# A change to a kernel

A Trainium2 kernel in raw Bass. Each change is traced through the code before it is run; then its result is given, and at the end why.

## The inputs

The reference program's inputs, by name, type and shape:

~~~text
x: float32 [8, 128, 128]
ctx_1024: float32 [8, 128, 128]
L0_attn_wq: float32 [1024, 128]
L0_attn_wk: float32 [1024, 128]
L0_attn_wv: float32 [1024, 128]
L0_attn_wo: float32 [128, 1024]
L0_xattn_Wq: float32 [128, 128]
L0_xattn_bq: float32 [128]
L0_xattn_Wk: float32 [128, 128]
L0_xattn_bk: float32 [128]
L0_xattn_Wv: float32 [128, 128]
L0_xattn_bv: float32 [128]
L0_ffn_Wg: float32 [128, 8]
L0_ffn_bg: float32 [8]
L0_ffn_We: float32 [128, 128]
L0_ffn_be: float32 [128]
L1_attn_W_attn: float32 [128, 384]
L1_attn_b_attn: float32 [384]
L1_attn_W_proj: float32 [128, 128]
L1_attn_b_proj: float32 [128]
L1_xattn_Wq: float32 [128, 128]
L1_xattn_Wk: float32 [128, 128]
L1_xattn_Wv: float32 [128, 128]
L1_ffn_w_gate: float32 [512, 128]
L1_ffn_w_up: float32 [512, 128]
L1_ffn_w_down: float32 [128, 512]
~~~

## The kernel

This version passes the check below. Parts that the changes do not touch are left out, as marked.

~~~python
from contextlib import ExitStack
import concourse.bass as bass
from concourse import mybir
ALU = mybir.AluOpType
ACT = mybir.ActivationFunctionType
F32 = mybir.dt.float32
F32R = mybir.dt.float32r
F16 = mybir.dt.float16
BF16 = mybir.dt.bfloat16
I32 = mybir.dt.int32
AX_X = mybir.AxisListType.X
P = 128
NB = 8
NTOK = NB * P
H = 16
DH0 = 64
G = 8
DH1 = 8
INNER = 512
NE = 8
NPAIR = NB // 2
TP = 2 * P
HP = 2 * H
QP = HP // 4
VW = 96
NPROJ = 12
SLOTS_PT = 3
N = (3, 3, 2, 4, 4)
B0 = (0, 3, 6, 0, 4)
LAST = tuple(b + n - 1 for b, n in zip(B0, N))
MIDS, LATES = (0, 1, 2), (3, 4)
GROUP = tuple(g for g in MIDS for _ in range(N[g]))
ON_POOL = (0, 3)
NQ = NPAIR * QP
AHEAD = 5
TICKS0 = NQ + 3
T1 = NQ
GAP = 2
SCALE0 = DH0 ** -0.5
SCALE1 = DH1 ** -0.5
SCALEX = P ** -0.5
EPS = 1e-5
MAGIC = 1.5 * 2.0 ** 23
RSQRT_BITS = 0x5F3759DF
MASKED = -1e30
NW = INNER * P
def decoder(nc, x_tok, x_T, ctx_T, wq0, wk0, wv0, wo0, xwq0, xbq0, xwk0, xbk0, xwv0, xbv0,
            wge, bge, wqk1, bqk1, wv1, bv1, wp1, bp1, xwq1, xwq1s, xwk1, xwk1s, xwv1,
            wgu, wdn, rot, decay, out):
    k_piece = nc.dram_tensor("k_piece", [2, P, NTOK], F16, kind="Internal").ap()
    q_piece = nc.dram_tensor("q_piece", [2, P, NTOK], F16, kind="Internal").ap()
    with ExitStack() as ctx:
        def sb(name, shape, dt=F32):
            return ctx.enter_context(nc.sbuf_tensor(name, shape, dt))
        def sem(name):
            return ctx.enter_context(nc.semaphore(name))
        PS = ctx.enter_context(nc.psum_tensor("PS", [P, 8, 512], F32))
        xt = sb("xt", [P, NB, P])
        xT = sb("xT", [P, NTOK])
        cT = sb("cT", [P, NTOK])
        w0 = sb("w0", [P, 3, 1024])
        w0h = sb("w0h", [P, 3, 1024], F32R)
        w0l = sb("w0l", [P, 3, 1024], F32R)
        wo = sb("wo", [P, G, P])
        xh = sb("xh", [P, NTOK], F32R)
        xl = sb("xl", [P, NTOK], F32R)
        arena = sb("arena", [P, 32768], F16)
        VN = sb("VN", [P, 2048])
        V = sb("V", [P, 2, HP, VW])
        PT = sb("PT", [P, SLOTS_PT, 512])
        On = sb("On", [P, HP, DH0])
        OT = sb("OT", [P, 2, G, P])
        En = sb("En", [P, H, P], F16)
        rowmax = sb("rowmax", [P, P])
        MR = sb("MR", [P, 2, P], F16)
        ident = sb("ident", [P, P])
        ident_b = sb("ident_b", [P, P], BF16)
        maskq = sb("maskq", [P, P], BF16)
        maskk = sb("maskk", [P, P], BF16)
        res = sb("res", [P, NB, P])
        stats = sb("stats", [P, NB, 6])
        mv = sb("mv", [P, NB, 2])
        rstd = sb("rstd", [P, NB])
        shift = sb("shift", [P, NB])
        nwt = sb("nwt", [P, 3, NB])
        rec = sb("rec", [P, 2, H])
        wx0 = sb("wx0", [P, 3, P])
        bx0 = sb("bx0", [P, 2])
        bvx0 = sb("bvx0", [P, P])
        wge_s = sb("wge_s", [P, P + NE])
        bge_s = sb("bge_s", [P, P + NE])
        w1 = sb("w1", [P, 3, P])
        b1 = sb("b1", [P, 2])
        bv1_s = sb("bv1_s", [P, P])
        wp1_s = sb("wp1_s", [P, P])
        bp1_s = sb("bp1_s", [P, P])
        wx1 = sb("wx1", [P, 5, P])
        rot_s = sb("rot_s", [P, 4, P])
        decay_s = sb("decay_s", [P, P])
        wgu_s = sb("wgu_s", [P, 2 * INNER])
        wdn_s = sb("wdn_s", [P, INNER])
        wabs = sb("wabs", [P, 4])
        wscl = sb("wscl", [P, 8])
        ones = sb("ones", [P, P])
        hs = sb("hs", [P, 4, 4])
        sm8 = sb("sm8", [P, 8, NB])
        lgt = sb("lgt", [P, NB, NE])
        def part(i, n=4096):
            return arena[:, i * n:(i + 1) * n]
        def flat(x):
            return x.rearrange("p a b -> p (a b)")
        QA = [part(0), part(3)]
        QB = [part(1), part(4)]
        KA = [part(2), part(5)]
        w0f, Vf, af = flat(w0[:]), V[:].rearrange("p a n c -> p (a n c)"), arena[:].bitcast(F32)
        ab = arena[:].bitcast(BF16)
        tB = w0f[:, 0:NTOK]
        mA, mC, kx0, vx0 = (w0f[:, NTOK + i * 512:NTOK + (i + 1) * 512] for i in range(4))
        stacks = [arena[:, 0:12288], arena[:, 12288:24576], Vf[:, 0:4096].bitcast(F16)]
        Kst, Qst = ([st.rearrange("p (i n t) -> p i n t", i=2, n=H)[:, i] for st in stacks] for i in range(2))
        VE = [af[:, 12288 + B0[g] * H * 32:12288 + (B0[g] + N[g]) * H * 32]
              for g in MIDS]
        o1 = Vf[:, 4096:5120].rearrange("p (i c) -> p i c", i=2)
        On1, OnT1 = Vf[:, 5120:5120 + P], Vf[:, 5120 + P:5120 + 2 * P]
        VNh = VN[:].bitcast(F16)
        kph, kpl, qph, qpl = (VNh[:, i * NTOK:(i + 1) * NTOK] for i in range(4))
        def two(first, offset, n, where=af):
            return dict(zip(LATES, (where[:, x + first:x + first + n] for x in (0, offset))))
        def ring(both):
            return {g: x.rearrange("p (i c) -> p i c", i=2) for g, x in both.items()}
        lA, lC, lD, lE = (dict(zip(LATES, (x, Vf[:, i * 512:(i + 1) * 512])))
                          for i, x in enumerate((mA, mC, kx0, vx0)))
        kx1, vx1, x5r = (two(i * 512, 6144, 512) for i in range(3))
        hb, th = (ring(two(1536 + i * 1024, 6144, 1024)) for i in range(2))
        x5q, x5T = (two(7168 + i * 512, 12288, 512, ab) for i in range(2))
        hi, hT = (ring(two(8192 + i * 1024, 12288, 1024, ab)) for i in range(2))
        LBANKS = {3: (5, 6, 7), 4: (4, 0, 1)}
        def gate_bank(b):
            return 6 if b < B0[-1] else 2 * (b % 2)
        def down_bank(b):
            return LBANKS[LATES[b >= B0[-1]]][0]
        wob = flat(wo[:]).bitcast(BF16)
        wgu_i, wdn_i = wob[:, 0:2 * INNER], wob[:, 2 * INNER:3 * INNER]
        def head(buf, n):
            return buf[:, n * P:(n + 1) * P]
        def by_column(buf, i):
            v = buf.rearrange("p (n a g t) -> p a g n t", a=2, g=G, t=8)
            return v[:, :, 2 * (i % 4):2 * (i % 4) + 2, :, :]
        def bank(i):
            return PS[:, i, :]
        named = {}
        def s(name):
            if name not in named:
                named[name] = sem(name)
            return named[name]
        qk_in = [sem("qk_in0"), sem("qk_in1")]
        pj_free = [sem("pj_free0"), sem("pj_free1")]
        s1_free = [sem(f"s1_free{i}") for i in range(3)]
        block = ctx.enter_context(nc.Block())
        PJ = ((0, 1, 2), (3, 4, 5), (6, 7), (8, 9), (10, 11), (12, 13), (14, 15, 16), (17, 18, 19))
        def next_projection(t, k):
            banks = PJ[t % QP]
            return ((t // QP + 1, banks[k]),) if t < NQ - QP and k < len(banks) else ()
        def quad_bank(Q):
            return 3 if Q in (1, 3) else 2
        def z_max(b):
            return 4 * b - 3 if b else 0
        def z_out(o):
            return 4 * (o // 2) + 2 + o % 2 - (o // 2 == NB - 1)
        def z_y(b):
            return 4 * b + 4 - (b == NB - 1)
        def u1(b):
            return 4 * b + (GAP if b >= B0[-1] else 0)
        TICKS = {}
        def plan(kind, g, t, k, places, ffn_from=(0, 0)):
            F = 12 + 2 * N[g]
            steps = {"mid": (0, 2, 3, 4, 5, 6, 7, 8, 9, 11, 12, 13, 14, 15, 17, 18, 19, 20, 21),
                     "late": (0, 2, 3, 4, 6, 7, 9, 10, 11, *range(12, F + 1), F + 1, F + 3)}[kind]
            roots = {"mid": (0, 9, 15), "late": (0, 7, F + 1)}[kind]
            for i in steps:
                if kind == "late" and i == 12:
                    t, k = max((t, k), ffn_from)
                TICKS.setdefault((t, places[k]), []).append((kind, g, i))
                skip = 1 + (WAITS[kind] if i in roots and g in ON_POOL else 0)
                if t >= TICKS0:
                    skip += SLACK[kind].get(i, 0)
                t, k = t + (k + skip) // len(places), (k + skip) % len(places)
            return t, k
        WAITS = {"mid": 3, "late": 6}
        SLACK = {"mid": {}, "late": {10: 3}}
        at = plan("mid", 0, 4 * LAST[0] + 6, 1, (0, 2))
        at = plan("mid", 1, *max((at[0] + 1, 0), (4 * LAST[1] + 7, 0)), (0, 1, 2))
        at = plan("mid", 2, *max((at[0] + 1, 0), (4 * LAST[2] + 7, 0)), (0, 1))
        at = plan("late", 3, *max(at, (T1 + u1(LAST[3]) + 13, 0)), (0, 1))
        at = max(at, plan("late", 4, T1 + u1(LAST[4]) + 13, 0, (0, 1), at))
        TICKS1 = at[0] + 1 - T1
        q_use, k_use = {}, {}
        for u in range(TICKS1):
            for uses, at in ((q_use, 0), (k_use, 5)):
                for b in range(NB):
                    if 0 <= u - at - u1(b) < 4:
                        uses[b, u - at - u1(b)] = len(q_use) + len(k_use)
        def v_there(p, q):
            return (pj_free[q % 2], 10 * (p - 1) + (NPROJ + q) // 2 + 1) if p else (s("v_in"), q + 1)
        @block.sync
        def _(sp):
            sp.dma_start(xT[:], x_T).then_inc(s("ld_x"), 16)
            for name, i, w in (("ld_wk", 0, wk0), ("ld_wq", 1, wq0), ("ld_wv", 2, wv0)):
                for j in range(2):
                    cols = slice(j * 512, (j + 1) * 512)
                    sp.dma_start(w0[:, i, cols], w[:, cols]).then_inc(s(name + str(j)), 16)
            sp.dma_start(wo[:], wo0).then_inc(s("ld_wo"), 16)
            sp.dma_start(xt[:], x_tok).then_inc(s("ld_wo"), 16)
            sp.dma_start(cT[:], ctx_T).then_inc(s("ld_ctx"), 16)
            for dst, src in ((wx0[:, 0, :], xwq0), (wx0[:, 1, :], xwk0), (wx0[:, 2, :], xwv0),
                             (bx0[:, 0:1], xbq0), (bx0[:, 1:2], xbk0),
                             (wx1[:, 0, :], xwq1), (wx1[:, 1, :], xwq1s), (wx1[:, 2, :], xwk1),
                             (wx1[:, 3, :], xwk1s), (wx1[:, 4, :], xwv1),
                             (rot_s[:], rot)):
                sp.dma_start(dst, src).then_inc(s("ld_ctx"), 16)
            sp.dma_start(wgu_s[:], wgu).then_inc(s("ld_late"), 16)
            sp.dma_start(wdn_s[:], wdn).then_inc(s("ld_late"), 16)
            for dst, src in ((bvx0[:], xbv0.partition_broadcast(P)), (wge_s[:], wge),
                             (bge_s[:], bge.partition_broadcast(P)),
                             (w1[:, 0:2, :], wqk1), (w1[:, 2, :], wv1), (b1[:], bqk1),
                             (bv1_s[:], bv1.partition_broadcast(P)), (wp1_s[:], wp1),
                             (bp1_s[:], bp1.partition_broadcast(P)), (decay_s[:], decay)):
                sp.dma_start(dst, src).then_inc(s("ld_mid"), 16)
            for p in range(NPAIR):
                b = p % 2
                lower = (pj_free[1], 10 * (p - 1) + 4) if p else (s("qk_lo"), 8)
                for (split, count), dst in (((s("qk_hi"), 8 * p + 8), QA), (lower, QB)):
                    sp.wait_ge(split, count)
                    sp.dma_start(dst[b][64:P, :], dst[b][0:64, :]).then_inc(qk_in[b], 16)
            for h in MIDS:
                cols = slice(B0[h] * P, (B0[h] + N[h]) * P)
                sp.wait_ge(s(f"stack_zero{h}"), 1)
                for x, hi_, lo_, piece, stack, order in (("k", kph, kpl, k_piece, Kst[h], (0, 0, 1, 1)),
                                                         ("q", qph, qpl, q_piece, Qst[h], (0, 1, 0, 1))):
                    for i, src in enumerate((hi_, lo_)):
                        sp.wait_ge(s(f"{x}p_{('hi', 'lo')[i]}{h}"), 1)
                        sp.dma_start(piece[i][:, cols], src[:, cols]).then_inc(s(f"{x}_out{h}"), 16)
                    sp.wait_ge(s(f"{x}_out{h}"), 32)
                    for row, i in enumerate(order):
                        sp.dma_start(stack[8 * row:8 * row + 8, :, :],
                                     piece[i].rearrange("(n d) t -> d n t", d=DH1)[:, :, cols])\
                            .then_inc(s(f"stack_in{h}"), 16)
            for b in range(NB):
                g = LATES[b >= B0[-1]]
                sp.wait_ge(s(f"xn{g}"), 2 * N[g] + b - B0[g] + 1)
                sp.dma_start(out[b], xt[:, b, :]).then_inc(s("out_sem"), 16)
            sp.wait_ge(s("out_sem"), 16 * NB)
        def tok(x, n=4):
            return x[:, 0:n * P].rearrange("p (b d) -> p b d", b=n)
        def tokens(x, g):
            return x[:, B0[g] * P:(B0[g] + N[g]) * P]
        def batches(x, g):
            return x[:, B0[g]:B0[g] + N[g]]
        def part_of(x, g):
            return x[:, 0:N[g] * P]
        @block.gpsimd
        def _(pool):
            step = [0]
            ts, tt = nc.gpsimd.tensor_scalar, nc.gpsimd.tensor_tensor
            def link(ins):
                step[0] += 1
                ins.then_inc(s("pool_step"), 1)
                pool.wait_ge(s("pool_step"), step[0])
            pool.memset(ident[:], 0.0)
            link(pool.memset(ident_b[:], 0.0))
            for m in (ident, ident_b):
                m = pool.affine_select(out=m[:], in_=m[:], compare_op=ALU.not_equal, fill=1.0,
                                       base=0, pattern=[[-1, P]], channel_multiplier=1)
            m.then_inc(s("ident_set"), 1)
            link(pool.memset(V[:, :, :, DH0:VW], 0.0))
            pool.memset(V[:, :, :, DH0:DH0 + 1], 1.0).then_inc(s("v_ones"), 1)
            pool.memset(En[:], 0.0)
            link(pool.memset(MR[:], 0.0))
            link(pool.affine_select(out=En[:], in_=En[:], compare_op=ALU.not_equal, fill=1.0,
                                    base=0, pattern=[[-1, H], [0, P]], channel_multiplier=1))
            pool.affine_select(out=En[:], in_=En[:], compare_op=ALU.not_equal, fill=1.0,
                               base=-32, pattern=[[-1, H], [0, P]], channel_multiplier=1)\
                .then_inc(s("setup"), 1)
            pool.memset(maskq[:], 0.0)
            pool.memset(maskk[:], 0.0)
# ... lines 286 to 295 left out
            def rsqrt(g, k):
                if g not in ON_POOL:
                    return
                v, y, e = (nwt[:, i, B0[g]:B0[g] + N[g]] for i in range(3))
# ... lines 300 to 311 left out
            def add_bias(g, k, bias, event):
                pool.wait_ge(s(f"xn{g}"), N[g] * (k + 1))
                tt(tok(tokens(tB, g), N[g]), batches(xt, g), bias.unsqueeze(1).broadcast_to([P, N[g], P]), ALU.add)\
                    .then_inc(s(event), 1)
            def ternary(n):
                src, dst = ((wgu_s[:, 0:INNER], wgu_i[:, 0:INNER]),
                            (wgu_s[:, INNER:2 * INNER], wgu_i[:, INNER:2 * INNER]), (wdn_s[:], wdn_i[:]))[n]
                link(ts(src, src, wscl[:, 4 + n:5 + n], MAGIC, ALU.mult, ALU.add))
                link(ts(src, src, MAGIC + 1.0, MAGIC - 1.0, ALU.min, ALU.max))
                ts(dst, src, MAGIC, None, ALU.subtract).then_inc(s("w_int"), 1)
            def zero(g):
                pool.wait_ge(*((s("sk_done"), 24), (s("sk_done"), NQ), (s("pv_done"), NQ))[g])
                x = (af[:, 0:6144], af[:, 6144:12288], Vf[:, 0:4096])[g]
                pool.memset(x, 0.0).then_inc(s(f"stack_zero{g}"), 1)
            def mid(g, i):
                if i == 0:
                    rsqrt(g, 0)
# ... lines 329 to 346 left out
                if i == 19 and g == 2:
                    ternary(2)
            def late(g, i):
                if i == 0:
                    rsqrt(g, 0)
                    pool.wait_ge(s("k1_mul"), g - 2)
                    tt(part_of(kx1[g], g), part_of(lD[g], g), part_of(lC[g], g), ALU.add).then_inc(s("k1_rot"), 1)
                if i == 4:
                    pool.wait_ge(s("q_mul"), g - 2)
                    tt(part_of(lA[g], g), part_of(lA[g], g), part_of(lE[g], g), ALU.add).then_inc(s("q_rot"), 1)
                if i == 7:
                    rsqrt(g, 1)
                if i == 13 + 2 * N[g]:
                    rsqrt(g, 2)
            def run(t, k):
                for kind, g, i in TICKS.get((t, k), ()):
                    (mid if kind == "mid" else late)(g, i)
            for t in range(T1 + TICKS1):
                for k in range(3):
                    run(t, k)
        @block.tensor
        def _(pe):
            mm, turn = nc.tensor.matmul, nc.tensor.transpose
            def tiles(g, dst, lhsT, rhs, shared=False):
                for b in range(N[g]):
                    c = slice(b * P, (b + 1) * P)
                    m = mm(dst[:, c], lhsT[:, c], rhs if shared else rhs[:, c], start=True, stop=True)
                return m
# ... lines 375 to 407 left out
            def scores_q(Q):
                p, q = Q // QP, Q % QP
                if q == 0:
                    pe.wait_ge(qk_in[p % 2], 32 * (p // 2 + 1))
                if Q >= 2:
                    pe.wait_ge(s("max_done"), Q if Q > AHEAD - 1 else Q - 1)
                for h in range(4):
                    n, dst = 4 * q + h, bank(quad_bank(Q))[:, h * P:(h + 1) * P]
                    mm(dst, head(QB[p % 2], n), head(KA[p % 2], n), start=True, stop=False)
                    m = mm(dst, head(QA[p % 2], n), head(KA[p % 2], n), start=False, stop=True)
                m.then_inc(s("sq_done"), 1)
# ... lines 419 to 431 left out
            def weigh(Q):
                p, q = Q // QP, Q % QP
                pe.wait_ge(s("exp_done"), Q + 1)
                pe.wait_ge(*v_there(p, q))
                if Q:
                    pe.wait_ge(s("norm_done"), Q)
                for h in range(4):
                    m = mm(bank(4)[:, h * VW:(h + 1) * VW], PT[:, Q % SLOTS_PT, h * P:(h + 1) * P],
                           V[:, p % 2, 4 * q + h, :], start=True, stop=True)
                m.then_inc(s("pv_done"), 1)
            def turn_max(b):
                z = z_max(b)
                if z:
                    pe.wait_ge(s("turn_free"), z)
                else:
                    pe.wait_ge(s("v_in"), 8)
                pe.wait_ge(s("max_done"), 4 * b + 4)
                turn(bank(5)[0:H, 0:P], rowmax[:, b * H:(b + 1) * H], ident[:]).then_inc(s("turn_done"), 1)
            def turn_out(o):
                pe.wait_ge(s("turn_free"), z_out(o))
                pe.wait_ge(s("norm_done"), 2 * o + 2)
                for r in range(4):
                    n = 8 * (o % 4) + 2 * r
                    m = turn(bank(5)[:, r * P:(r + 1) * P], On[:, n:n + 2, :], ident[:])
                m.then_inc(s("turn_done"), 1)
            def project_out(b):
                pe.wait_ge(s("turn_free"), z_y(b))
                if b == 0:
                    pe.wait_ge(s("ld_wo"), 32)
                for g in range(G):
                    m = mm(bank(5)[:, 0:P], OT[:, b % 2, g, :], wo[:, g, :], start=(g == 0), stop=(g == G - 1))
                m.then_inc(s("turn_done"), 1)
            def project_next(t, k):
                for p, i in next_projection(t, k):
                    if i < NPROJ:
                        project(p, i)
                    else:
                        turn_v(p, i - NPROJ)
            def turn_x(g, k, at):
                for b in range(N[g]):
                    pe.wait_ge(s(f"xn{g}"), N[g] * k + b + 1)
                    m = turn(bank(at)[:, b * P:(b + 1) * P], xt[:, B0[g] + b, :], ident[:])
                m.then_inc(s(f"pe_x{g}"), 1)
                return
            def mid(g, i):
                if i == 0:
                    if g == 0:
# ... lines 479 to 484 left out
                if i == 3:
                    pe.wait_ge(s("kx0"), g + 1)
                    turn_x(g, 0, 6)
                if i == 4:
                    pe.wait_ge(s("vx0"), g + 1)
# ... lines 490 to 502 left out
                if i == 12:
                    turn_x(g, 1, 7)
                if i == 13:
                    pe.wait_ge(s(f"xT{g}"), 2)
# ... lines 507 to 512 left out
                if i == 18:
                    turn_x(g, 2, 6)
                if i == 19:
                    pe.wait_ge(s(f"xT{g}"), 3)
                    mm(part_of(bank(7), g), w1[:, 1, :], tokens(xT, g), start=True, stop=True).then_inc(s("pe_k1a"), 1)
                if i == 20:
                    mm(part_of(bank(6), g), w1[:, 0, :], tokens(xT, g), start=True, stop=True).then_inc(s("pe_q1a"), 1)
                if i == 21:
                    pe.wait_ge(s(f"kp_lo{g}"), 1)
                    tiles(g, part_of(bank(7), g), tokens(xT, g), w1[:, 2, :], True).then_inc(s("pe_v1a"), 1)
            def scores1(w, b, q, of_keys):
                if w >= 3:
                    pe.wait_ge(s1_free[w % 3], w // 3)
                else:
                    pe.wait_ge(s("max_done"), NQ)
                g = GROUP[b]
                pe.wait_ge(s(f"stack_in{g}"), 128)
                if of_keys:
                    pe.wait_ge(s("mr1_done"), b + 1)
                t = slice((b - B0[g]) * P, (b - B0[g] + 1) * P)
                K, Q, dst = Kst[g], Qst[g], bank(w % 3)
                mm(dst, ident_b[:], (maskk if of_keys else maskq)[:].unsqueeze(1).broadcast_to([P, 4, P]),
                   start=True, stop=False)
                for h in range(4):
                    n, part_ = 4 * q + h, dst[:, h * P:(h + 1) * P]
                    if of_keys:
                        mm(part_, K[:, n, t], Q[:, n, t], start=False, stop=False)
                        m = mm(part_, En[:, n, :], MR[:, b % 2, :], start=False, stop=(h == 3))
                    else:
                        m = mm(part_, Q[:, n, t], K[:, n, t], start=False, stop=(h == 3))
                m.then_inc(s("scores1_done"), 1)
            def weigh1(b, q):
                v, w = 4 * b + q, k_use[b, q]
                pe.wait_ge(s1_free[w % 3], w // 3 + 1)
                if q == 0:
                    pe.wait_ge(s(f"ve_done{GROUP[b]}"), 1)
                    if b:
                        pe.wait_ge(s("o1_out"), b)
                for r in range(4):
                    g = GROUP[b]
                    n = (b - B0[g]) * H + 4 * q + r
                    m = mm(bank(3)[32 * r:32 * r + 32, q * P:(q + 1) * P], VE[g][:, 32 * n:32 * n + 32],
                           PT[:, v % SLOTS_PT, r * P:(r + 1) * P], start=True, stop=True)
                m.then_inc(s("pv1_done"), 1)
            def scores(u):
                for b in range(NB):
                    if 0 <= u - u1(b) < 4:
                        scores1(q_use[b, u - u1(b)], b, u - u1(b), False)
                    if u - u1(b) == 4:
                        w = q_use[b, 3]
                        pe.wait_ge(s1_free[w % 3], w // 3 + 1)
                        for at, read in ((10, "on1_done"), (11, "onT1_done"), (12, "res1_done")):
                            outs = len([c for c in range(NB) if u1(c) + at < u])
                            if outs:
                                pe.wait_ge(s(read), outs)
                        if b:
                            pe.wait_ge(s("mr1_done"), b)
                        turn(bank(4)[0:H, 0:P], rowmax[:, b * H:(b + 1) * H], ident[:])\
                            .then_inc(s("pe_mt1"), 1)
                for b in range(NB):
                    if 5 <= u - u1(b) < 9:
                        scores1(k_use[b, u - u1(b) - 5], b, u - u1(b) - 5, True)
            def outputs(u):
                for b in range(NB):
                    if 6 <= u - u1(b) < 10:
                        weigh1(b, u - u1(b) - 6)
                for b in range(NB):
                    step_out = u - u1(b) - 10
                    if 0 <= step_out <= 2:
                        pe.wait_ge(s("mr1_done"), len([c for c in range(NB) if u1(c) + 4 <= u]))
                    if step_out == 0:
                        pe.wait_ge(s("o1_out"), b + 1)
                        if b:
                            pe.wait_ge(s("res1_done"), b)
                        for q in range(4):
                            m = turn(bank(4)[:, q * P:(q + 1) * P], o1[:, b % 2, q * P:(q + 1) * P], ident[:])
                        m.then_inc(s("pe_ot1"), 1)
                    if step_out == 1:
                        pe.wait_ge(s("on1_done"), b + 1)
                        turn(bank(4)[:, 0:P], On1, ident[:]).then_inc(s("pe_on1"), 1)
                    if step_out == 2:
                        pe.wait_ge(s("onT1_done"), b + 1)
                        mm(bank(4)[:, P:2 * P], OnT1, wp1_s[:], start=True, stop=True).then_inc(s("pe_y1"), 1)
            def late(g, i):
                if i == 0:
                    if g == LATES[0]:
                        pe.wait_ge(s("turn_free"), 8 * NPAIR)
                        pe.wait_ge(s("qp_lo2"), 1)
                        pe.wait_ge(s("ve_done2"), 1)
                    else:
                        pe.wait_ge(s("res1_done"), NB)
                    mm(part_of(bank(LBANKS[g][1]), g), wx1[:, 2, :], tokens(cT, g), start=True, stop=True)
                    mm(part_of(bank(LBANKS[g][2]), g), wx1[:, 3, :], tokens(cT, g), start=True, stop=True).then_inc(s("pe_k1"), 1)
                    tiles(g, part_of(bank(LBANKS[g][0]), g), tokens(cT, g), wx1[:, 4, :], True).then_inc(s("pe_vx1"), 1)
                if i == 3:
                    pe.wait_ge(s("vx1"), g - 2)
                    turn_x(g, 0, 5)
                if i == 4:
                    pe.wait_ge(s("k1_mul"), g - 2)
                    pe.wait_ge(s(f"xT{g}"), 1)
                    mm(part_of(bank(LBANKS[g][1]), g), wx1[:, 0, :], tokens(xT, g), start=True, stop=True)
                    mm(part_of(bank(LBANKS[g][2]), g), wx1[:, 1, :], tokens(xT, g), start=True, stop=True).then_inc(s("pe_q"), 1)
                if i == 6:
                    pe.wait_ge(s("k1_rot"), g - 2)
                    pe.wait_ge(s("q_rot"), g - 2)
                    tiles(g, part_of(bank(LBANKS[g][0]), g), part_of(kx1[g], g), part_of(lA[g], g)).then_inc(s("pe_sx1"), 1)
                if i == 7:
                    pe.wait_ge(s("sx1"), g - 2)
                    tiles(g, part_of(bank(LBANKS[g][1]), g), part_of(lD[g], g), part_of(vx1[g], g)).then_inc(s("pe_ox1"), 1)
                if i == 11:
                    pe.wait_ge(s("x5q"), g - 2)
                    for b in range(N[g]):
                        c = slice(b * P, (b + 1) * P)
                        m = turn(bank(LBANKS[g][0]).bitcast(BF16)[:, c], x5q[g][:, c], ident_b[:])
                    m.then_inc(s("pe_x5T"), 1)
                if 12 <= i <= 12 + 2 * N[g] and i % 2 == 0:
                    j = i // 2 - 6
                    if j == 0:
                        pe.wait_ge(s("x5T"), g - 2)
                        pe.wait_ge(s("w_int"), 3)
                    if j < N[g]:
                        b = B0[g] + j
                        before = [c for c in range(b) if gate_bank(c) == gate_bank(b)]
                        if before:
                            pe.wait_ge(s("h_done"), before[-1] + 1)
                        for k in range(2):
                            m = mm(bank(gate_bank(b) + k), x5T[g][:, j * P:(j + 1) * P],
                                   wgu_i[:, k * INNER:(k + 1) * INNER], start=True, stop=True)
                        m.then_inc(s("pe_gu"), 1)
                    if j:
                        down(B0[g] + j - 1)
            def down(b):
                g = LATES[b >= B0[-1]]
                pe.wait_ge(s("h_int"), b + 1)
                if b:
                    pe.wait_ge(s("res_f1"), b)
                for c in range(4):
                    m = turn(bank(down_bank(b)).bitcast(BF16)[:, c * P:(c + 1) * P],
                             hi[g][:, b % 2, c * P:(c + 1) * P], ident_b[:])
                m.then_inc(s("pe_hT"), 1)
                pe.wait_ge(s("hT"), b + 1)
                for c in range(4):
                    m = mm(bank(down_bank(b))[:, 0:P], hT[g][:, b % 2, c * P:(c + 1) * P],
                           wdn_i[:, c * P:(c + 1) * P], start=(c == 0), stop=(c == 3))
                m.then_inc(s("pe_down"), 1)
            def run(t, k):
                for kind, g, i in TICKS.get((t, k), ()):
                    (mid if kind == "mid" else late)(g, i)
            for i in range(NPROJ):
                project(0, i)
            pe.wait_ge(s("ident_set"), 1)
            for q in range(4):
                turn_v(0, q)
            pe.wait_ge(s("vn_in"), 4)
            for Q in range(AHEAD):
                scores_q(Q)
                if Q < 4:
                    turn_v(0, 4 + Q)
            pe.wait_ge(s("setup"), 1)
            turn_max(0)
            for t in range(TICKS0):
                project_next(t, 0)
                if t < NQ:
                    scores_k(t)
                if t % 4 == 3 and t < NQ - 1:
                    turn_max(t // 4 + 1)
                project_next(t, 1)
                if t == 1:
                    pe.wait_ge(s("w_abs"), 1)
                    pe.wait_ge(s("masks"), 1)
                    mm(bank(6)[:, 0:3], ones[:], wabs[:, 0:3], start=True, stop=True)\
                        .then_inc(s("pe_wsum"), 1)
                run(t, 0)
                if 1 <= t <= NQ:
                    weigh(t - 1)
                project_next(t, 2)
                run(t, 1)
                if t % 2 and t >= 3:
                    turn_out((t - 3) // 2)
                if t + AHEAD < NQ:
                    scores_q(t + AHEAD)
                if t % 4 == 2 and t >= 6:
                    project_out((t - 6) // 4)
                run(t, 2)
                if t >= T1:
                    scores(t - T1)
                    outputs(t - T1)
            for u in range(TICKS0 - T1, TICKS1):
                run(T1 + u, 0)
                scores(u)
                run(T1 + u, 1)
                outputs(u)
                run(T1 + u, 2)
        @block.scalar
        def _(act):
# ... lines 708 to 715 left out
            def by_head(buf, i):
                return buf.rearrange("p (n g t) -> p g n t", g=G, t=8)[:, 2 * (i % 4):2 * (i % 4) + 2, :, :]
# ... lines 718 to 727 left out
                    m.then_inc(s("qk_hi"), 1)
                else:
                    fn(by_head(VN[:], i), src, ACT.Copy).then_inc(s("vn_in") if p == 0 else pj_free[i % 2], 1)
            def empty_turned_v(p, q):
                i = NPROJ + q
                at = 4 + q % 4 if p == 0 else i % 2
                act.wait_ge(s("proj_done"), 20 * p + i + 1)
                if q == 0 and p >= 2:
                    act.wait_ge(s("pv_done"), QP * (p - 1))
                src = bank(at)[0:64, :].rearrange("p (n a d) -> p n a d", n=4, a=2)
                for a in range(2):
                    m = fn(V[a * 64:(a + 1) * 64, p % 2, 4 * q:4 * q + 4, 0:DH0], src[:, :, a, :], ACT.Copy)
                m.then_inc(pj_free[i % 2] if p else s("v_in"), 1)
            def exp0(Q):
                act.wait_ge(s("sk_done"), Q + 1)
                if Q >= SLOTS_PT:
                    act.wait_ge(s("pv_done"), Q - SLOTS_PT + 1)
                fn(PT[:, Q % SLOTS_PT, :], bank(3), ACT.Exp, scale=SCALE0).then_inc(s("exp_done"), 1)
            def empty_next(t, k):
                for p, i in next_projection(t, k):
                    if i < NPROJ:
                        empty_projection(p, i)
                    else:
                        empty_turned_v(p, i - NPROJ)
            def normalise(g, k):
                act.wait_ge(s(f"rstd{g}"), k + 1)
                for b in range(B0[g], B0[g] + N[g]):
                    fn(xt[:, b, :], res[:, b, :], ACT.Identity, bias=shift[:, b:b + 1],
                       scale=rstd[:, b:b + 1]).then_inc(s(f"xn{g}"), 1)
            def copy_x(g, k, at):
                act.wait_ge(s(f"pe_x{g}"), k + 1)
                fn(tokens(xT, g), part_of(bank(at), g), ACT.Copy).then_inc(s(f"xT{g}"), 1)
            def mid(g, i):
                if i == 0:
                    act.wait_ge(s("pe_kx0"), g + 1)
                    fn(part_of(kx0, g), part_of(bank(6), g), ACT.Identity, bias=bx0[:, 1:2]).then_inc(s("kx0"), 1)
                    act.wait_ge(s("pe_vx0"), g + 1)
                    fn(part_of(vx0, g), part_of(bank(7), g), ACT.Copy).then_inc(s("vx0"), 1)
                if i == 2:
                    normalise(g, 0)
                if i == 3:
                    copy_x(g, 0, 6)
                if i == 4:
                    act.wait_ge(s("pe_q0"), g + 1)
                    fn(part_of(mA, g), part_of(bank(7), g), ACT.Identity, bias=bx0[:, 0:1]).then_inc(s("q0"), 1)
                if i == 6:
                    act.wait_ge(s("sub0"), g + 1)
                    fn(part_of(mC, g), part_of(mC, g), ACT.Exp, scale=SCALEX).then_inc(s("exp0"), 1)
                if i == 7:
                    act.wait_ge(s("pe_p0"), g + 1)
                    fn(part_of(mA, g), part_of(bank(7), g), ACT.Copy).then_inc(s("p0T"), 1)
                if i == 11:
                    normalise(g, 1)
                if i == 12:
                    copy_x(g, 1, 7)
                if i == 14:
                    act.wait_ge(s("gate_sub"), g + 1)
                    fn(batches(lgt, g), batches(lgt, g), ACT.Exp).then_inc(s("gate_exp"), 1)
                if i == 17:
                    normalise(g, 2)
                if i == 18:
                    copy_x(g, 2, 6)
                if i == 19:
                    act.wait_ge(s("pe_k1a"), g + 1)
                    fn(tokens(kph, g), part_of(bank(7), g), ACT.Identity, bias=b1[:, 1:2]).then_inc(s(f"kp_hi{g}"), 1)
                if i == 20:
                    act.wait_ge(s("pe_q1a"), g + 1)
                    fn(tokens(qph, g), part_of(bank(6), g), ACT.Identity, bias=b1[:, 0:1]).then_inc(s(f"qp_hi{g}"), 1)
            def scores(u):
                for b in range(NB):
                    if 5 <= u - u1(b) < 9:
                        q = u - u1(b) - 5
                        v, w = 4 * b + q, k_use[b, q]
                        act.wait_ge(s("scores1_done"), w + 1)
                        if v >= SLOTS_PT:
                            act.wait_ge(s("pv1_done"), v - SLOTS_PT + 1)
                        fn(PT[:, v % SLOTS_PT, :], bank(w % 3), ACT.Exp, scale=SCALE1)\
                            .then_inc(s1_free[w % 3], 1)
            def outputs(u):
                for b in range(NB):
                    if u - u1(b) == 11:
                        act.wait_ge(s("pe_on1"), b + 1)
                        fn(OnT1, bank(4)[:, 0:P], ACT.Copy).then_inc(s("onT1_done"), 1)
                    if u - u1(b) == 9:
                        act.wait_ge(s("pv1_done"), 4 * b + 4)
                        if b >= 2:
                            act.wait_ge(s("pe_ot1"), b - 1)
                        fn(o1[:, b % 2, :], bank(3), ACT.Copy).then_inc(s("o1_out"), 1)
            def late(g, i):
                if i == 0:
                    act.wait_ge(s("pe_vx1"), g - 2)
                    fn(part_of(vx1[g], g), part_of(bank(LBANKS[g][0]), g), ACT.Copy).then_inc(s("vx1"), 1)
                if i == 2:
                    normalise(g, 0)
                if i == 3:
                    copy_x(g, 0, 5)
                if i == 9:
                    normalise(g, 1)
                if i == 11:
                    act.wait_ge(s("pe_x5T"), g - 2)
                    fn(part_of(x5T[g], g), bank(LBANKS[g][0]).bitcast(BF16)[:, 0:N[g] * P], ACT.Copy).then_inc(s("x5T"), 1)
                if 12 <= i <= 12 + 2 * N[g] and i % 2 == 0:
                    j = i // 2 - 6
                    if j == 0:
                        act.wait_ge(s("gu_scale"), g - 2)
                    if j < N[g]:
                        b = B0[g] + j
                        act.wait_ge(s("pe_gu"), b + 1)
                        if b >= 2:
                            act.wait_ge(s("h_done"), b - 1)
                        fn(th[g][:, b % 2, :], bank(gate_bank(b)), ACT.Tanh, scale=sm8[:, 4, b:b + 1])\
                            .then_inc(s("tanh"), 1)
                    if j:
                        b = B0[g] + j - 1
                        act.wait_ge(s("pe_hT"), b + 1)
                        if b >= 2:
                            act.wait_ge(s("pe_down"), b - 1)
                        fn(hT[g][:, b % 2, :], bank(LBANKS[g][0]).bitcast(BF16)[:, 0:INNER], ACT.Copy).then_inc(s("hT"), 1)
                if i == 15 + 2 * N[g]:
                    normalise(g, 2)
            def run(t, k):
                for kind, g, i in TICKS.get((t, k), ()):
                    (mid if kind == "mid" else late)(g, i)
            for i in range(NPROJ):
                empty_projection(0, i)
            act.wait_ge(s("v_ones"), 1)
            for q in range(QP):
                empty_turned_v(0, q)
            for t in range(TICKS0):
                empty_next(t, 0)
                if t < NQ:
                    exp0(t)
                empty_next(t, 1)
                run(t, 0)
                empty_next(t, 2)
                run(t, 1)
                run(t, 2)
                if t >= T1:
                    scores(t - T1)
                    outputs(t - T1)
            for u in range(TICKS0 - T1, TICKS1):
                run(T1 + u, 0)
                scores(u)
                run(T1 + u, 1)
                outputs(u)
                run(T1 + u, 2)
        @block.vector
        def _(dve):
            step = [0]
            V_ = nc.vector
            tt, ts, stt = V_.tensor_tensor, V_.tensor_scalar, V_.scalar_tensor_tensor
            def link(ins):
                step[0] += 1
                ins.then_inc(s("dve_step"), 1)
                dve.wait_ge(s("dve_step"), step[0])
            def over(x, n, width):
                return x.unsqueeze(1).broadcast_to([P, n, width])
            def across(x, n, width):
                return x.unsqueeze(2).broadcast_to([P, n, width])
            dve.wait_ge(s("hi"), 1)
            tt(xl[:], xT[:], xh[:].bitcast(F32), ALU.subtract).then_inc(s("lo"), 1)
            for w in range(3):
                for j in range(2):
                    cols = slice(512 * j, 512 * j + 512)
                    dve.wait_ge(s("hi"), 2 * w + j + 2)
                    tt(w0l[:, w, cols], w0[:, w, cols], w0h[:, w, cols].bitcast(F32), ALU.subtract)\
                        .then_inc(s("lo"), 1)
            def lower_parts(p, i):
                at = i % 8 if p == 0 else i % 2
                src = bank(at).rearrange("p (g n t) -> p g n t", g=2, t=8)
                dve.wait_ge(s("qk_hi"), 8 * p + i + 1)
                upper = by_column((KA, QA)[i // 4][p % 2][0:64, :], i)
                lower = by_column((KA[p % 2][64:P, :], QB[p % 2][0:64, :])[i // 4], i)
                for a in range(2):
                    m = tt(lower[:, a], src[a * 64:(a + 1) * 64], upper[:, a], ALU.subtract)
                m.then_inc(s("qk_lo") if p == 0 else pj_free[i % 2], 1)
            def maxima(Q):
                dve.wait_ge(s("sq_done"), Q + 1)
                V_.reduce_max(rowmax[:, 4 * Q:4 * Q + 4], tok(bank(quad_bank(Q))), AX_X)\
                    .then_inc(s("max_done"), 1)
            def negated_maxima(event, count, src, b, done):
                dve.wait_ge(s(event), count)
                link(ts(MR[0:H, b % 2, :], src[0:H, 0:P], -1.0, None, ALU.mult))
                stt(MR[32:32 + H, b % 2, :], src[0:H, 0:P], -1.0, MR[0:H, b % 2, :],
                    ALU.mult, ALU.subtract).then_inc(s(done), 1)
            def max_rows(b):
                if b == 0:
                    dve.wait_ge(s("setup"), 1)
                if b >= 2:
                    dve.wait_ge(s("sk_done"), 4 * (b - 1))
                negated_maxima("turn_done", z_max(b) + 1, bank(5), b, "turn_free")
            def normalize(Q):
                n = 4 * (Q % QP)
                o = bank(4)[:, 0:4 * VW].rearrange("p (n d) -> p n d", n=4)
                dve.wait_ge(s("pv_done"), Q + 1)
                if Q >= QP:
                    dve.wait_ge(s("turn_done"), z_out((Q - QP) // 2) + 1)
                link(V_.reciprocal(rec[:, Q % 2, 0:4], o[:, :, DH0]))
                tt(On[:, n:n + 4, :], o[:, :, 0:DH0], across(rec[:, Q % 2, 0:4], 4, DH0), ALU.mult)\
                    .then_inc(s("norm_done"), 1)
            def place_out(o):
                b = o // 2
                dve.wait_ge(s("turn_done"), z_out(o) + 1)
                src = bank(5).rearrange("p (r a g t) -> p r a g t", r=4, a=2, g=G)
                dst = OT[:, b % 2, :, :].rearrange("p g (m h t) -> p h m g t", h=2, t=8)
                if b >= 2 and o % 2 == 0:
                    dve.wait_ge(s("turn_done"), z_y(b - 2) + 1)
                for h in range(2):
                    for a in range(2):
                        m = V_.tensor_copy(dst[a * 64:(a + 1) * 64, h, 4 * (o % 2):4 * (o % 2) + 4],
                                           src[h * 64:(h + 1) * 64, :, a])
                m.then_inc(s("turn_free"), 1)
            def add_out(b):
                if b == 0:
                    dve.wait_ge(s("ld_wo"), 32)
                dve.wait_ge(s("turn_done"), z_y(b) + 1)
                tt(res[:, b, :], bank(5)[:, 0:P], xt[:, b, :], ALU.add).then_inc(s("turn_free"), 1)
            def lower_next(t, k):
                for p, i in next_projection(t, k):
                    if i < 8:
                        lower_parts(p, i)
            def moments(g, *last):
# ... lines 950 to 954 left out
                for b in range(B0[g], B0[g] + N[g]):
                    m = V_.bn_aggr(mv[:, b, :], stats[:, b, :])
                if g in ON_POOL:
                    m.then_inc(s(f"moments{g}"), 1)
                    return
# ... lines 960 to 968 left out
                stt(batches(shift, g), batches(mv, g)[:, :, 0], -1.0, r, ALU.mult, ALU.mult)\
                    .then_inc(s(f"rstd{g}"), 1)
            def mid(g, i):
                hb4 = slice(B0[g], B0[g] + N[g])
                if i == 0:
# ... lines 974 to 1027 left out
            def scores(u):
                for b in range(NB):
                    if 0 <= u - u1(b) < 4:
                        q = u - u1(b)
                        w = q_use[b, q]
                        dve.wait_ge(s("scores1_done"), w + 1)
                        V_.reduce_max(rowmax[:, b * H + 4 * q:b * H + 4 * q + 4], tok(bank(w % 3)), AX_X)\
                            .then_inc(s1_free[w % 3], 1)
                    if u - u1(b) == 4:
                        if b >= 2:
                            dve.wait_ge(s("scores1_done"), k_use[b - 2, 3] + 1)
                        negated_maxima("pe_mt1", b + 1, bank(4), b, "mr1_done")
# ... lines 1040 to 1054 left out
            def hidden_product(b):
                g = LATES[b >= B0[-1]]
                h, sc = hb[g][:, b % 2, :], hs[:, 2 * (g - 3) + b % 2, :]
                dve.wait_ge(s("tanh"), b + 1)
                link(stt(h, th[g][:, b % 2, :], 1.0, bank(gate_bank(b)), ALU.add, ALU.mult))
                stt(h, bank(gate_bank(b) + 1), sm8[:, 5, b:b + 1], h, ALU.mult, ALU.mult)\
                    .then_inc(s("h_done"), 1)
                dve.wait_ge(s("h_done"), b + 1)
                link(V_.tensor_reduce(sc[:, 0:1], h, AX_X, ALU.max, apply_absolute_value=True))
            def hidden_round(b):
                g = LATES[b >= B0[-1]]
                h, sc = hb[g][:, b % 2, :], hs[:, 2 * (g - 3) + b % 2, :]
                link(ts(sc[:, 1:2], sc[:, 0:1], 1e-5, 1.0 / 127.0, ALU.max, ALU.mult))
                link(V_.reciprocal(sc[:, 2:3], sc[:, 1:2]))
                link(ts(h, h, sc[:, 2:3], MAGIC, ALU.mult, ALU.add))
                if b >= 2:
                    dve.wait_ge(s("pe_hT"), b - 1)
                ts(hi[g][:, b % 2, :], h, MAGIC + 127.0, MAGIC, ALU.min, ALU.subtract).then_inc(s("h_int"), 1)
                link(ts(sm8[:, 6, b:b + 1], sc[:, 1:2], wscl[:, 2:3], None, ALU.mult))
            def add_down(b):
                dve.wait_ge(s("pe_down"), b + 1)
                stt(res[:, b, :], bank(down_bank(b))[:, 0:P], sm8[:, 6, b:b + 1], xt[:, b, :],
                    ALU.mult, ALU.add).then_inc(s("res_f1"), 1)
            def late(g, i):
                hb4 = slice(B0[g], B0[g] + N[g])
                if i == 0:
                    moments(g, s("res1_done"), B0[g] + N[g])
                    dve.wait_ge(s("pe_k1"), g - 2)
                    tt(tok(part_of(lD[g], g), N[g]), tok(part_of(bank(LBANKS[g][1]), g), N[g]), over(rot_s[:, 2, :], N[g], P), ALU.mult)
                    tt(tok(part_of(lC[g], g), N[g]), tok(part_of(bank(LBANKS[g][2]), g), N[g]), over(rot_s[:, 3, :], N[g], P), ALU.mult).then_inc(s("k1_mul"), 1)
                if i == 4:
                    dve.wait_ge(s("pe_q"), g - 2)
                    tt(tok(part_of(lA[g], g), N[g]), tok(part_of(bank(LBANKS[g][1]), g), N[g]), over(rot_s[:, 0, :], N[g], P), ALU.mult)
                    tt(tok(part_of(lE[g], g), N[g]), tok(part_of(bank(LBANKS[g][2]), g), N[g]), over(rot_s[:, 1, :], N[g], P), ALU.mult).then_inc(s("q_mul"), 1)
                if i == 6:
                    dve.wait_ge(s("pe_sx1"), g - 2)
                    tt(tok(part_of(lD[g], g), N[g]), tok(part_of(bank(LBANKS[g][0]), g), N[g]), over(decay_s[:], N[g], P), ALU.mult).then_inc(s("sx1"), 1)
                if i == 7:
                    dve.wait_ge(s("pe_ox1"), g - 2)
                    link(tt(batches(res, g), tok(part_of(bank(LBANKS[g][1]), g), N[g]), batches(xt, g), ALU.add))
                    moments(g)
                if i == 10:
# ... lines 1097 to 1122 left out
            def run(t, k):
                for kind, g, i in TICKS.get((t, k), ()):
                    (mid if kind == "mid" else late)(g, i)
            for i in range(8):
                lower_parts(0, i)
# ... lines 1128 to 1167 left out
def kernel(**inputs):
# ... lines 1169 to 1173 left out
    def by_group(w):
        return c(w.reshape(2, G, DH0, P).transpose(3, 1, 0, 2).reshape(P, 1024))
# ... lines 1176 to 1183 left out
    def twice(t):
        return np.repeat(t, 2, axis=1).T.astype(f32)
# ... lines 1186 to 1211 left out
    args = [nc.dram_tensor(n, a.shape, mybir.dt.from_np(a.dtype), kind="ExternalInput").ap()
            for n, a in arrays.items()]
    result = nc.dram_tensor("out", (NB, P, P), F32, kind="ExternalOutput").ap()
# ... lines 1215 to 1218 left out
~~~

## The check

Each version is built for the chip and then run in the instruction-level simulator with its race detector on. The run must end, and the outputs must be finite and agree with the reference within bounds. A version can fail by a data race, a semaphore race, a deadlock, NaN or inf, wrong values, a read of memory that it has not written, or a refusal by the build. The simulator fills memory that was never written with NaN and refuses most reads of bytes that still belong to an earlier tile. The race detector takes semaphore waits and drains, with what follows from them, as order. Queue order serves between TensorE's matmuls and transposes, except in the row-tile case below; on another engine it does not order a compute instruction's write after an earlier compute instruction's read, whatever the distance. It also counts as data races, when nothing orders them, two engines on one PSUM bank and 32-partition quadrant, reads included; two matmuls from different row tiles of one tiling mode into one bank and quadrant; and two Pool instructions in which different Q7 cores both read or both write the same 16 partitions, the cores being counted from each operand's start partition. A wait on an engine's compute instruction covers its earlier compute instructions. Most reads of SBUF or PSUM bytes last written under another tensor's name are refused, padding included.

## Change 1, to the kernel above

~~~diff
--- before.py
+++ after.py
@@ -187,7 +187,7 @@
                 t, k = t + (k + skip) // len(places), (k + skip) % len(places)
             return t, k
         WAITS = {"mid": 3, "late": 6}
-        SLACK = {"mid": {}, "late": {10: 3}}
+        SLACK = {"mid": {}, "late": {2: 1, 9: 1, 10: 3, 12: 3, 13: 1, 14: 3, 15: 1, 16: 3, 17: 1, 18: 3, 19: 1}}
         at = plan("mid", 0, 4 * LAST[0] + 6, 1, (0, 2))
         at = plan("mid", 1, *max((at[0] + 1, 0), (4 * LAST[1] + 7, 0)), (0, 1, 2))
         at = plan("mid", 2, *max((at[0] + 1, 0), (4 * LAST[2] + 7, 0)), (0, 1))
@@ -606,7 +606,7 @@
                     tiles(g, part_of(bank(LBANKS[g][0]), g), tokens(cT, g), wx1[:, 4, :], True).then_inc(s("pe_vx1"), 1)
                 if i == 3:
                     pe.wait_ge(s("vx1"), g - 2)
-                    turn_x(g, 0, 5)
+                    turn_x(g, 0, LBANKS[g][0])
                 if i == 4:
                     pe.wait_ge(s("k1_mul"), g - 2)
                     pe.wait_ge(s(f"xT{g}"), 1)
@@ -820,7 +820,7 @@
                 if i == 2:
                     normalise(g, 0)
                 if i == 3:
-                    copy_x(g, 0, 5)
+                    copy_x(g, 0, LBANKS[g][0])
                 if i == 9:
                     normalise(g, 1)
                 if i == 11:
~~~

### Trace

1. Hunks, in order.
 - `SLACK["late"]` gains entries for steps 2, 9, 12 to 19; step 10 stays 3. It moves late-group steps among ticks, and so `TICKS1`.
 - PE `late` i == 3: `turn_x` goes from bank 5 to `LBANKS[g][0]`, which is 5 for g=3 and 4 for g=4.
 - ACT `late` i == 3: `copy_x` reads the same bank.

2. The schedule by hand. NQ=32, TICKS0=35, T1=32. Mid 0 runs from (14,1) to (28,1), mid 1 from (29,0) to (35,1), mid 2 from (36,0) to (45,1). Late 3 starts at (57,0), since u1(3)=12. In half ticks from 57, with `WAITS` 6 on roots 0, 7 and 21:
 - Old g3: i0 at 0, i7 at 11, i12 at 24, i20 at 32, i21 at 33, i23 at 40, end 41.
 - New g3: i0 0, i2 7, i3 9, i4 10, i6 11, i7 12, i9 19, i10 21, i11 25, i12 26, i13 30, i14 32, i15 36, i16 38, i17 42, i18 44, i19 48, i20 50, i21 51, i23 58, end 59.
 - g4 starts at 32+30+13=75, half tick 36. New: i0 36, i2 37, i3 39, i4 40, i6 41, i7 42, i9 43, i10 45, i11 49. Then `max((t, k), ffn_from)` puts i12 at 59.
 
 So g4 steps 0 to 11 now interleave with g3's steps 15 to 21, while the two feed-forward parts still do not overlap.

3. Does g4 now meet g3 in PSUM? During those steps g3 uses `gate_bank(b)` = 6 with 7, and `down_bank` = 5. g4 uses LBANKS[4] = 4, 0, 1. With the old bank 5, g4's i3 at 39 would have landed among `down` calls; the edit moves it to 4. The sets are disjoint.

4. Is bank 4 free for g4's turn? Its users in order:
 - The output projection is read by DVE. PE i0 closes that with `pe.wait_ge(s("res1_done"), NB)`.
 - `tiles(...)` at i0 writes bank 4 and ACT copies it to `vx1[4]`. PE i3 waits `vx1` >= 2, after that read.
 - ACT `copy_x(4, 0, 4)` waits `pe_x4` >= 1 and increments `xT4`. PE i4 waits `xT4` >= 1, so the i6 write into bank 4 (`pe_sx1`) comes after the copy.

 For g=3 the bank is 5 as before.

5. Could the shared SBUF scratch collide? g4's `kx1`, `vx1`, `x5r`, `hb`, `th` lie 6144 float32 elements above g3's, and `hi`, `hT`, `x5q`, `x5T` lie 12288 bf16 elements above. g3's highest end is ab 11264, equal to af 5632, below 6144; g4's highest is ab 23552 = af 11776, below the VE area at 12288. `lA..lE` of g4 are Vf 0:2048, the group 2 stack; `res1_done` >= 8 follows its last scores. g3's lie in w0f. `hs` is indexed by `2 * (g - 3) + b % 2`; `nwt`, `res`, `xt`, `xT` and the printed `sm8` uses go by batch. No overlap is visible.

6. Semaphore counts under interleaving. `rstd`, `xn`, `pe_x`, `xT` carry the group in the name. `vx1`, `k1_mul`, `q_mul`, `pe_q`, `sx1`, `pe_x5T`, `x5T` count g-2, and g3's increment for each comes at a step at or before 25, ahead of g4's 36. `h_done`, `tanh`, `h_int`, `pe_hT`, `hT`, `pe_down`, `res_f1` count by batch: g3's 0 to 3 finish before g4's first at 59. No wait can be met by the wrong group.

7. Can the new order deadlock? PE, ACT and Pool walk the same `TICKS` lists, g3 first where a tick is shared (half tick 36: g3 i15, then g4 i0). PE and ACT place `scores` and `outputs` alike; the DVE loop is left out. The last `outputs` is u1(7)+12=42, t=74, before g4's i0. Scores and outputs wait on nothing that late steps produce. g3's moved steps use only banks 5, 6, 7 beside them. Pool's g4 i0 and i4 precede g3's `rsqrt(g, 2)` at 51, and need `k1_mul` and `q_mul` from the same g4 steps. Each chain waits backward or within its own step in the printed lines.

8. Do the loops reach the added ticks? `TICKS1 = at[0] + 1 - T1` is taken after g4's end, and all printed loops run to it. `q_use` and `k_use` list the same (b, q) in the same order, since every score falls before the extension. The `SLACK` key 20 is absent and `.get(i, 0)` covers it.

9. Left out: the `late` step 10 lines, part of `moments`, and the DVE main loop. They are not guessed at.

10. Weighing. The riskiest new access is g4's transpose into bank 4 after the vx1 tiles and the output stage; `pe.wait_ge(s("vx1"), g - 2)` and the earlier `res1_done` wait close it, and the `xT4` wait protects it afterwards. The longer spacing only reorders independent groups. No fault is found in the printed lines; the forecast is a pass.

Verdict before the run: it passes the check (chance of passing: 90 in 100).

### Result

The version passed the check.

## Why change 1 passed

A near version failed with a data race:

~~~text
PsumBankConflict: PSUM bank conflict (core 0): DVE READ(PS) and the earlier PE WRITE(PS) both use PSUM bank 5, partitions 0-31, and nothing orders them: the earlier instruction is PE instruction #2093 and engine DVE is only synchronized with PE instructions through #2089.
Prior Instruction I-3457 :  PE Matmult wait:S[xn4]>=4 out=[dt.float32@PS_set+2944:[[4096, 128], [1, 128]]] in=[dt.float32@ident_set:[[128, 128], [1, 128]], dt.float32@xt_set+896:[[1024, 128], [1, 128]]] start_tensor_calc=True stop_tensor_calc=True is_transpose=True tile_size=(128, 128) tile_position=(0, 0)  update:S[pe_x4]++1
[cut]
~~~

From that version to this one:

~~~diff
--- before.py
+++ after.py
@@ -31,5 +31,5 @@
 MIDS, LATES = (0, 1, 2), (3, 4)
 GROUP = tuple(g for g in MIDS for _ in range(N[g]))
-ON_POOL = (0, 1, 2, 3)
+ON_POOL = (0, 3)
 NQ = NPAIR * QP
 AHEAD = 5
@@ -607,5 +607,5 @@
                 if i == 3:
                     pe.wait_ge(s("vx1"), g - 2)
-                    turn_x(g, 0, 5)
+                    turn_x(g, 0, LBANKS[g][0])
                 if i == 4:
                     pe.wait_ge(s("k1_mul"), g - 2)
@@ -821,5 +821,5 @@
                     normalise(g, 0)
                 if i == 3:
-                    copy_x(g, 0, 5)
+                    copy_x(g, 0, LBANKS[g][0])
                 if i == 9:
                     normalise(g, 1)
~~~

The weakest place is group 4's step 3. The new `SLACK` stretches group 3's feed-forward part over group 4's early steps: group 3's step 16, which runs `down(1)`, falls on half tick 38 from tick 57, and group 4's step 3 on 39. Group 3's down products stay in bank 5, since `down_bank(b)` is `LBANKS[3][0]`.

`turn_x(g, 0, LBANKS[g][0])` and the matching `copy_x` send group 4 to bank 4. `pe.wait_ge(s("vx1"), g - 2)` follows the copy of that bank's earlier contents, and PE step 4's wait on `xT4` precedes the `pe_sx1` write.

The near version had the same `SLACK` but kept `turn_x(g, 0, 5)`. Its message names `PS_set+2944` = 5·512 + 3·128 and `xt_set+896`, batch 7: the last of group 4's four turns, #2093. DVE was ordered only through #2089, the instruction before those turns. The DVE read is likely `add_down(1)` after its `pe_down` wait; the message does not name it.

The rule is the check's, and the PSUM page agrees: two engines on one bank and quadrant need ordering. The `ON_POOL` difference leaves both late schedules unchanged.

Before the change, group 3's last `down` fell on half tick 32 and group 4's step 3 on 38. The `xn4` wait likely covered the last DVE read; the DVE lines are partly left out.

On a chip. No chip run of this version is shown, and a pass in the simulator leaves that open.

The trace in hindsight. The forecast was right. Step 3 decided it: it saw that bank 5 "would have landed among `down` calls" and that bank 4 is disjoint; step 4 closed bank 4's earlier and later users.

Step 2, "g3's steps 15 to 21": group 4's steps 0 to 11 span half ticks 36 to 49, which hold group 3's steps 15 to 19; steps 20 and 21 are at 50 and 51.

Step 5, "ab 11264, equal to af 5632": `hT` ends at 9216 + 1024 = 10240, af 5120. "ab 23552 = af 11776" should be 22528, af 11264. Both stay clear of 6144 and 12288.

Step 9 admits the left-out DVE loop, on which step 7's deadlock answer partly rests; the pass settles that doubt for this build in the simulator.

To carry over. When a schedule change makes two groups' phases overlap, list the PSUM banks each uses at the overlapping steps, and check that any fixed bank number shared by both is replaced in the writer and the reader alike, or that the accesses to that bank are ordered.
